# Recurrent memory cell, rotary attention and routed expert block over image tokens

A Trainium2 kernel in raw Bass, and a series of changes to it. Each change is traced through the code, then its result is given.

The kernel takes 32 images of 38 tokens, held as 16 pairs, through token embedding, a recurrent scan, a cell output projection, rotary attention and a routed expert layer. In `cell_output_stage` the pairs go in four groups of four: the sync queue loads `o`, the scalar engine takes `tanh`, and the vector engine forms `a` and `cell`. The tensor engine then transposes `cell` and multiplies it by `wo`, and the vector engine adds the product to `h_all` and normalises it into `xh_all` and `xn`. A second transpose and a scaled copy write `xnT`. Each engine runs its own program, and counting semaphores such as `a_ready`, `c_ready`, `ct_out` and `y_done` order every write of a buffer against its readers.

## The inputs

The reference program's inputs, by name, type and shape:

~~~text
x: float32 [32, 3, 96, 96]
cls_tok: float32 [1, 1, 256]
L0_tok_W: float32 [768, 256]
L0_tok_b: float32 [256]
L0_tok_cls_token: float32 [1, 1, 256]
L0_tok_pos_embedding: float32 [1, 37, 256]
L0_tok_gamma: float32 [256]
L0_tok_beta: float32 [256]
L0_attn_W_in: float32 [256, 256]
L0_attn_W_k: float32 [256, 256]
L0_attn_W_v: float32 [256, 256]
L0_attn_W_q: float32 [256, 256]
L0_attn_W_beta: float32 [256, 256]
L0_attn_b_beta: float32 [8, 32]
L0_attn_W_out: float32 [256, 256]
L0_ffn_wq: float32 [256, 256]
L0_ffn_wk: float32 [256, 256]
L0_ffn_wv: float32 [256, 256]
L0_ffn_wo: float32 [256, 256]
L0_ffn_w_router: float32 [256, 8]
L0_ffn_wg: float32 [8, 256, 704]
L0_ffn_wu: float32 [8, 256, 704]
L0_ffn_wd: float32 [8, 704, 256]
L0_ffn_g1: float32 [256]
L0_ffn_g2: float32 [256]
~~~

## The kernel

This version passes the check below. Parts that the changes do not touch are left out, as marked.

~~~python
from contextlib import ExitStack
import concourse.bass as bass
from concourse import mybir
from concourse.alu_op_type import AluOpType as ALU
ACT = mybir.ActivationFunctionType
AX = mybir.AxisListType
F32 = mybir.dt.float32
BF16 = mybir.dt.bfloat16
ds = bass.ds
P = 128
IMAGES = 32
PATCHES = 36
T = PATCHES + 2
E = 256
EC = E // P
DPATCH = 768
DC = DPATCH // P
PAIRS = IMAGES // 2
SLOT = 64
TOKENS = IMAGES * T
NH_CELL, NCELL = 8, 32
B4 = P // NCELL
B8 = IMAGES // B4
CHUNK = B8 * T
HEADS, DH = 16, 16
HG = HEADS // EC
EXPERTS = 8
HID = 704
TOPK = 2
TILES = (TOKENS * TOPK + EXPERTS * (P - 1)) // P
PARTS = 3
EPS_LN = 1e-5
EPS_RMS = 1e-6
class Mem:
# ... lines 35 to 42 left out
    def sb(self, name, shape, dt=F32):
        return self.stack.enter_context(self.nc.sbuf_tensor(name, shape, dt))
    def sem(self, name):
        return self.nc.alloc_semaphore(f"{self.stage}_{name}")
def pair_columns(ap, p, n=1):
    return ap[:, :, ds(p * 2 * T, 2 * T * n)].rearrange("q c (i t) -> q c i t", t=T)
def tokens_stage(nc, d, ps, h_all, zT, ident):
    GROUP = 4
    GROUPS = PAIRS // GROUP
    with Mem(nc, "tokens") as m:
# ... lines 53 to 72 left out
        def _(sp):
            sp.dma_start(w[:], d["tok_W"]).then_inc(w_in, 16)
            for s in range(GROUP):
                sp.dma_start(xt[:, s], d["xT"][s]).then_inc(x_in[s], 16)
            for t, src in ((pos, "t_pos"), (bias, "t_bias"), (gamma, "t_gamma"), (beta, "t_beta")):
                sp.dma_start(t[:], d[src]).then_inc(tab_in, 16)
            sp.dma_start(ident[:], d["ident"]).then_inc(tab_in, 16)
            with sp.Fori(1, GROUPS) as g:
                for s in range(GROUP):
                    sp.wait_ge(proj_done, GROUP * g + (s + 1 - GROUP))
                    sp.dma_start(xt[:, s], d["xT"][ds(GROUP * g + s, 1)].rearrange("a p c n -> (a p) c n")
                                 ).then_inc(x_in[s], 16)
        @block.tensor
        def _(pe):
# ... lines 87 to 94 left out
            def turn(g, first):
                for s in range(GROUP):
# ... lines 97 to 101 left out
                    mm.then_inc(zt_done, 1)
            pe.wait_ge(w_in, 16)
            project(0, True)
            pe.wait_ge(tab_in, 80)
# ... lines 106 to 112 left out
        def _(dve):
            dve.wait_ge(tab_in, 80)
            dve.tensor_tensor(add[:], pos[:], bias[:], ALU.add).then_inc(add_ready, 1)
            dve.wait_ge(add_ready, 1)
            def alone(sem, value):
                dve.wait_ge(add_ready, 1)
                dve.wait_ge(sem, value)
            def inverse_deviation(k, g, source, st_ready, ready):
                alone(st_ready, GROUP * g + GROUP)
# ... lines 122 to 128 left out
            def group(g, first):
                for s in range(GROUP):
                    dve.wait_ge(proj_done, GROUP * g + s + 1)
                    dve.tensor_tensor(row(h_all, GROUP * g + s), ps[:, s, 0:E], add[:], ALU.add).then_inc(h_ready, 1)
                alone(h_ready, GROUP * g + GROUP)
                for s in range(GROUP):
                    dve.bn_stats(stats[:, s], row(h_all, GROUP * g + s)).then_inc(stats_ready, 1)
                inverse_deviation(0, g, stats, stats_ready, mv_ready)
                for s in range(GROUP):
# ... lines 138 to 142 left out
                for s in range(GROUP):
                    dve.wait_ge(g_ready, GROUP * g + s + 1)
                    dve.tensor_tensor(row(h_all, GROUP * g + s), n2[:, s], beta[:], ALU.add).then_inc(h0_ready, 1)
                alone(h0_ready, GROUP * g + GROUP)
                for s in range(GROUP):
                    dve.bn_stats(stats2[:, s], row(h_all, GROUP * g + s)).then_inc(stats2_ready, 1)
                inverse_deviation(1, g, stats2, stats2_ready, mv2_ready)
                for s in range(GROUP):
# ... lines 151 to 158 left out
        def _(act):
            def deviations(g):
                for k in range(2):
                    act.wait_ge(ve_ready, 2 * g + k + 1)
                    act.activation(sd[:, k], ve[:, k], ACT.Sqrt).then_inc(sd_ready, 1)
            def copy_out(g):
                for s in range(GROUP):
                    act.wait_ge(zt_done, GROUP * g + s + 1)
                    src = ps[:, GROUP + s, 0:E].rearrange("q (c i t) -> q c i t", c=EC, i=2)
                    for c in range(EC):
                        cp = act.activation(pair_columns(zT, GROUP * g + s)[:, c], src[:, c, :, 0:T], ACT.Copy)
                    cp.then_inc(zt_out, 1)
            deviations(0)
            with act.Fori(1, GROUPS) as g:
                deviations(g)
                copy_out(g - 1)
            copy_out(GROUPS - 1)
def projections_stage(nc, d, ps, zT, kn, qn, v_rows):
    TILES = -(-TOKENS // P)
    NV = 2 * E
    with Mem(nc, "projections") as m:
# ... lines 180 to 203 left out
        def _(sp):
            for t, src in ((wi, "W_in"), (wk, "W_k"), (wq, "W_q"), (wvb, "W_vb"), (bb, "b_beta"), (ones, "block_ones")):
                sp.dma_start(t[:], d[src]).then_inc(wts_in, 16)
            for h4 in range(B4):
                for b4 in range(B4):
                    if h4 == 0 and b4 == 0:
                        sp.wait_ge(qc_ready, len(cells))
                    sp.dma_start(qn[32 * b4:32 * b4 + 32, h4::B4, :], qT[32 * h4:32 * h4 + 32, :, cols(b4)]
                                 ).then_inc(turned, 16)
            sp.wait_ge(k_ready, 1)
            for h4 in range(B4):
                for b4 in range(B4):
                    sp.dma_start(kn[32 * b4:32 * b4 + 32, h4::B4, :], kT[32 * h4:32 * h4 + 32, :, cols(b4)]
                                 ).then_inc(turned, 16)
            for i in range(TILES):
                rows = min(P, TOKENS - i * P)
                sp.wait_ge(p2_ready, i + 1)
                sp.dma_start(v_rows[i * P:i * P + rows, :], parts[0:rows, i % 2].rearrange("p a n -> p (a n)")
                             ).then_inc(rows_out[i % 2], 16)
            sp.wait_ge(turned, 16 * 2 * B4 * B4)
            sp.wait_ge(rows_out[0], 16 * ((TILES + 1) // 2))
            sp.wait_ge(rows_out[1], 16 * (TILES // 2))
# ... lines 226 to 263 left out
        def _(act):
# ... lines 265 to 268 left out
            for j, (n, c) in enumerate(cells):
                act.wait_ge(mm_done, j + 1)
                if j >= 2:
                    act.wait_ge(xp2_ready, j - 1)
                act.activation(half[:, j % 2], ps[:, j % 2, 0:CHUNK], ACT.Tanh, scale=0.5).then_inc(th_ready, 1)
            for j, (n, c) in enumerate(cells):
                act.wait_ge(q_done, j + 1)
# ... lines 276 to 285 left out
            for i in range(TILES):
                rows = min(P, TOKENS - i * P)
                s = i % 2
                act.wait_ge(bx_ready, i + 1)
                act.activation(vb[0:rows, s, E:], vb[0:rows, s, E:], ACT.Tanh, scale=0.5).then_inc(bt_ready, 1)
                act.wait_ge(b_ready, i + 1)
                act.wait_ge(v_ready, i + 1)
# ... lines 293 to 298 left out
        def _(dve):
            for j, (n, c) in enumerate(cells):
                dve.wait_ge(th_ready, j + 1)
                dve.scalar_tensor_tensor(out=xpT[:, c, cols(n)], in0=half[:, j % 2], scalar=1.0,
                                         in1=ps[:, j % 2, 0:CHUNK], op0=ALU.add, op1=ALU.mult).then_inc(xp2_ready, 1)
# ... lines 304 to 327 left out
def scan_stage(nc, d, ps, kn, qn, v_rows, o_rows):
    HALF = B8 // 2
    N = HALF * E
    LAST = T - 1
    with Mem(nc, "scan") as m:
        S = [m.sb(f"state{a}", [P, N]) for a in range(2)]
# ... lines 334 to 345 left out
        beta_done, beta_ready, v1_done, o_out = (m.sem(n) for n in ("beta_done", "beta_ready", "v1_done", "o_out"))
        row_in, stored = ([m.sem(f"{n}{s}") for s in range(2)] for n in ("row_in", "stored"))
        zeroed, row_zeroed, const_in = m.sem("zeroed"), m.sem("row_zeroed"), m.sem("const_in")
        block = m.stack.enter_context(nc.Block())
        def st(ap):
            return ap.rearrange("q (b h i) -> q b h i", b=HALF, h=NH_CELL)
        def vec(ap, t, a):
            v = ap[:].rearrange("q h (b t) -> q b h t", t=T)[:, HALF * a:HALF * a + HALF, :, ds(t, 1)]
            return v.broadcast_to([P, HALF, NH_CELL, NCELL])
        def D(a):
            return ps[:, 2 * a:2 * a + 2, :].rearrange("q n (b h i) -> q (n b) h i", h=NH_CELL, i=NCELL)
        def cycles(eng, cycle, first=4, last=LAST + 1):
            for c in range(first):
                cycle(c, c % 2)
            with eng.Fori(first // 2, LAST // 2) as i:
                for s in range(2):
                    cycle(2 * i + s, s, i)
# ... lines 363 to 365 left out
        def _(sp):
            for t, src in ((sel, "part_rows_to_block"), (neg, "minus_block_ones"), (osel, "block_sum_to_row")):
                sp.dma_start(t[:], d[src]).then_inc(const_in, 16)
            rows = v_rows.rearrange("(g b t) (a n) -> a g b t n", g=B4, t=T, a=PARTS)
            def load(t, s):
                for a in range(PARTS):
                    sp.dma_start(vrow[B4 * a:B4 * a + B4, s].rearrange("q b k m -> q b (k m)"),
                                 rows[a][:, :, ds(t, 1), :].rearrange("g b t n -> g b (t n)")).then_inc(row_in[s], 16)
            def store(t, s):
                for k in range(4):
                    sp.dma_start(o_rows.rearrange("(g k b) t n -> k g b t n", g=B4, k=4)[k][:, :, ds(t, 1), :]
                                 .rearrange("g b t n -> g b (t n)"), obuf[4 * k:4 * k + 4, s]).then_inc(stored[s], 16)
            sp.wait_ge(row_zeroed, 1)
            load(0, 0)
            load(1, 1)
            def cycle(c, s, i=None):
                if i is not None or c >= 2:
                    sp.wait_ge(o_out, c - 1)
                    store(c - 2, s)
                if i is not None or c + 2 <= LAST:
                    sp.wait_ge(v1_done, c + 1)
                    load(c + 2, s)
            cycles(sp, cycle, last=LAST + 2)
            for s in range(2):
                sp.wait_ge(stored[s], 16 * 4 * (T // 2))
        @block.gpsimd
        def _(pool):
            def cycle(c, s, i=None):
                for a in range(2):
                    pool.wait_ge(beta_ready, 2 * c + 1 + a)
                    if i is None and c == 0:
                        pool.wait_ge(zeroed, 2)
                    else:
                        pool.wait_ge(s_ready[a], c)
                    pool.tensor_tensor(Tb[a][:], bsb[a][:], S[a][:], ALU.mult).then_inc(t_ready[a], 1)
            cycles(pool, cycle, last=LAST)
        @block.scalar
        def _(act):
# ... lines 404 to 408 left out
            def tanh(a, n):
                act.wait_ge(a_ready[a], n)
                act.activation(S[a][:], Tb[a][:], ACT.Tanh).then_inc(s_ready[a], 1)
            def cycle(c, s, i=None):
                if i is not None or c >= 2:
                    act.wait_ge(o_done[1], c - 1)
                    if i is not None or c >= 4:
                        stores = (c // 2 if i is None else i) - 1
                        act.wait_ge(stored[s], 64 * stores)
                    act.activation(obuf[:, s].rearrange("q b m -> q (b m)"), ps[0:16, 6 + s, :], ACT.Copy
# ... lines 419 to 424 left out
                if i is not None or c < LAST:
                    beta_copy(0, c + 1, False)
            beta_copy(0, 0, True)
            cycles(act, cycle, last=LAST + 2)
        @block.vector
        def _(dve):
# ... lines 431 to 433 left out
            for a in range(2):
                dve.memset(S[a][:], 0.0).then_inc(zeroed, 1)
            dve.wait_ge(zeroed, 2)
            def s_kn(a, c, first):
                if not first:
# ... lines 439 to 466 left out
        def _(pe):
            pe.wait_ge(const_in, 48)
            def rows(kind, a, s, bank, more):
                for n in range(2):
                    b = HALF * a + 2 * n
                    mm = pe.matmul(ps[:, bank + n, :].rearrange("q (b m) -> q b m", b=2), sel[:],
                                   vrow[:, s, b:b + 2, kind, :], start=True, stop=not more)
                return mm
            def sums(a):
                for n in range(2):
                    mm = pe.matmul(ps[:, 2 * a + n, :], neg[:], Pb[a][:, 512 * n:512 * n + 512], start=False, stop=True)
                mm.then_inc(r_done[a], 1)
            def outs(a, s):
# ... lines 480 to 484 left out
            def cycle(c, s, i=None):
                front, back = i is not None or c <= LAST, i is not None or c >= 1
                if front:
                    pe.wait_ge(p_ready[0], c + 1)
                    sums(0)
                    pe.wait_ge(beta_ready, 2 * c + 1)
                    rows(1, 1, s, 4, False).then_inc(beta_done, 1)
                if back:
                    pe.wait_ge(q_ready[0], c)
                    if i is not None or c >= 3:
                        pe.wait_ge(o_out, c - 2)
                    outs(0, 1 - s)
                if front:
                    if back:
                        pe.wait_ge(a_ready[1], c)
                    rows(0, 1, s, 2, True).then_inc(v1_done, 1)
                if i is not None or c < LAST:
                    passes = (c + 1) // 2 if i is None else i + s
                    pe.wait_ge(row_in[1 - s], 48 * passes + 48)
                    pe.wait_ge(a_ready[0], c + 1)
                    rows(0, 0, 1 - s, 0, True)
                    pe.wait_ge(beta_ready, 2 * c + 2)
                    rows(1, 0, 1 - s, 4, False).then_inc(beta_done, 1)
                if front:
                    pe.wait_ge(p_ready[1], c + 1)
                    sums(1)
                if back:
                    pe.wait_ge(q_ready[1], c)
                    outs(1, 1 - s)
            pe.wait_ge(row_in[0], 48)
            rows(1, 0, 0, 4, False).then_inc(beta_done, 1)
            rows(0, 0, 0, 0, True)
            cycles(pe, cycle)
def row(ap, p):
    return ap[:, ds(p, 1), :].rearrange("q a e -> q (a e)")
def ring(eng, step, count=PAIRS):
    for s in range(2):
        step(s, s, True)
    with eng.Fori(1, count // 2) as i:
        for s in range(2):
            step(2 * i + s, s, False)
def cell_output_stage(nc, d, ps, o_pad, h_all, xh_all, xnT, ident, wd, w_late, x_slots):
    GROUP = 4
    GROUPS = PAIRS // GROUP
    CT, Y, XT = 0, 2, 6
    with Mem(nc, "cell_output") as m:
        wo = m.sb("w_out_t", [P, EC, E])
        g1 = m.sb("g1_cols", [P, EC])
        o = m.sb("o_tile", [P, GROUP, E])
        th, a = m.sb("o_tanh", [P, GROUP, E]), m.sb("o_gate", [P, GROUP, E])
        cell = m.sb("cell", [P, GROUP, E])
        cellT = m.sb("cellT", [P, GROUP, E])
        stats, mv = m.sb("h1_stats", [P, GROUP, 6]), m.sb("h1_mv", [P, GROUP, 2])
        ve, sd, rs, vr, ms, rm, rr = (m.sb(n, [P, GROUP]) for n in (
            "h1_ve", "h1_sd", "h1_rs", "h1_vr", "xh_ms", "xh_rms", "xh_rrms"))
        xn = m.sb("xn", [P, GROUP, E])
        zero = m.sb("empty_slot", [P, E])
        (w_in, zeroed, zero_ready, emptied, th_ready, a_ready, c_ready, ct_done, ct_out, y_done, h_ready, st_ready,
         mv_ready, ve_ready, sd_ready, rs_ready, xh_ready, vr_ready, ms_ready, rm_ready, rr_ready, xn_ready, xt_done,
         xt_out) = (
            m.sem(n) for n in (
                "w_in", "zeroed", "zero_ready", "emptied", "th_ready", "a_ready", "c_ready", "ct_done", "ct_out",
                "y_done", "h_ready", "st_ready", "mv_ready", "ve_ready", "sd_ready", "rs_ready", "xh_ready",
                "vr_ready", "ms_ready", "rm_ready", "rr_ready", "xn_ready", "xt_done", "xt_out"))
        o_in = [m.sem(f"o_in{s}") for s in range(GROUP)]
        block = m.stack.enter_context(nc.Block())
        def bank(first_bank, s):
            return ps[:, first_bank + s % 2, 0:E]
        @block.sync
        def _(sp):
            sp.wait_ge(zeroed, 1)
            def load(g, first):
                for s in range(GROUP):
                    if not first:
                        sp.wait_ge(c_ready, GROUP * g + (s + 1 - GROUP))
                    for k in range(2):
                        sp.dma_start(o[SLOT * k:SLOT * k + T, s],
                                     o_pad[ds(2 * GROUP * g + 2 * s + k, 1)].rearrange("a t m -> (a t) m")
                                     ).then_inc(o_in[s], 16)
            load(0, True)
            sp.dma_start(wo[:], d["W_out"]).then_inc(w_in, 16)
            sp.dma_start(g1[:], d["g1"]).then_inc(w_in, 16)
            with sp.Fori(1, GROUPS) as g:
                load(g, False)
            sp.dma_start(wd[:], d["wd"]).then_inc(w_late, 16)
            sp.wait_ge(zero_ready, 1)
            sp.dma_start(x_slots.rearrange("(n q) e -> q n e", q=P),
                         zero[:].rearrange("q (a e) -> q a e", a=1).broadcast_to([P, TILES, E])).then_inc(emptied, 16)
            sp.wait_ge(emptied, 16)
        @block.scalar
        def _(act):
            def tanh(g, first):
                for s in range(GROUP):
                    act.wait_ge(o_in[s], 32 * g + 32)
                    if not first:
                        act.wait_ge(a_ready, GROUP * g + (s + 1 - GROUP))
                    act.activation(th[:, s], o[:, s], ACT.Tanh, scale=0.5).then_inc(th_ready, 1)
            def copy_cell(g, first):
                for s in range(GROUP):
                    act.wait_ge(ct_done, GROUP * g + s + 1)
                    if not first:
                        act.wait_ge(y_done, GROUP * g + (s + 1 - GROUP))
                    act.activation(cellT[:, s], bank(CT, s), ACT.Copy).then_inc(ct_out, 1)
            def copy_xn(g):
                for s in range(GROUP):
                    act.wait_ge(xt_done, GROUP * g + s + 1)
                    src = bank(XT, s).rearrange("q (c i t) -> q c i t", c=EC, i=2)
                    for c in range(EC):
                        cp = act.activation(pair_columns(xnT, GROUP * g + s)[:, c], src[:, c, :, 0:T], ACT.Copy,
                                            scale=g1[:, c:c + 1])
                    cp.then_inc(xt_out, 1)
            def roots(g):
                act.wait_ge(ve_ready, g + 1)
                act.activation(sd[:], ve[:], ACT.Sqrt).then_inc(sd_ready, 1)
                act.wait_ge(ms_ready, g + 1)
                act.activation(rm[:], ms[:], ACT.Sqrt).then_inc(rm_ready, 1)
            act.wait_ge(w_in, 32)
            tanh(0, True)
            tanh(1, False)
            copy_cell(0, True)
            roots(0)
            with act.Fori(1, GROUPS - 1) as g:
                tanh(g + 1, False)
                copy_cell(g, False)
                copy_xn(g - 1)
                roots(g)
            copy_cell(GROUPS - 1, False)
            copy_xn(GROUPS - 2)
            roots(GROUPS - 1)
            copy_xn(GROUPS - 1)
        @block.tensor
        def _(pe):
            def turn(g, first):
                for s in range(GROUP):
                    pe.wait_ge(c_ready, GROUP * g + s + 1)
                    if not first or s >= 2:
                        pe.wait_ge(ct_out, GROUP * g + s - 1)
                    for c in range(EC):
                        mm = pe.transpose(bank(CT, s)[:, c * P:(c + 1) * P], cell[:, s, c * P:(c + 1) * P], ident[:])
                    mm.then_inc(ct_done, 1)
            def product(g, first):
                for s in range(GROUP):
                    pe.wait_ge(ct_out, GROUP * g + s + 1)
                    if not first:
                        pe.wait_ge(h_ready, GROUP * g + (s + 1 - GROUP))
                    for c in range(EC):
                        mm = pe.matmul(ps[:, Y + s, 0:E], cellT[:, s, c * P:(c + 1) * P], wo[:, c, :],
                                       start=(c == 0), stop=(c == EC - 1))
                    mm.then_inc(y_done, 1)
            def turn_xn(g, first):
                for s in range(GROUP):
                    pe.wait_ge(xn_ready, GROUP * g + s + 1)
                    if not first or s >= 2:
                        pe.wait_ge(xt_out, GROUP * g + s - 1)
                    for c in range(EC):
                        mm = pe.transpose(bank(XT, s)[:, c * P:(c + 1) * P], xn[:, s, c * P:(c + 1) * P], ident[:])
                    mm.then_inc(xt_done, 1)
            pe.wait_ge(w_in, 32)
            turn(0, True)
            product(0, True)
            turn(1, False)
            product(1, False)
            turn_xn(0, True)
            with pe.Fori(2, GROUPS) as g:
                turn(g, False)
                product(g, False)
                turn_xn(g - 1, False)
            turn_xn(GROUPS - 1, False)
        @block.vector
        def _(dve):
            dve.memset(o[:].rearrange("q a e -> q (a e)"), 0.0).then_inc(zeroed, 1)
            dve.memset(zero[:], 0.0).then_inc(zero_ready, 1)
            def alone(sem, value):
                dve.wait_ge(zero_ready, 1)
                dve.wait_ge(sem, value)
            def front(g, first):
                for s in range(GROUP):
                    dve.wait_ge(th_ready, GROUP * g + s + 1)
                    dve.scalar_tensor_tensor(out=a[:, s], in0=th[:, s], scalar=1.0, in1=o[:, s], op0=ALU.add,
                                             op1=ALU.mult).then_inc(a_ready, 1)
                for s in range(GROUP):
                    dve.wait_ge(a_ready, GROUP * g + s + 1)
                    if not first:
                        dve.wait_ge(ct_done, GROUP * g + (s + 1 - GROUP))
                    dve.scalar_tensor_tensor(out=cell[:, s], in0=a[:, s], scalar=0.5, in1=o[:, s], op0=ALU.mult,
                                             op1=ALU.mult).then_inc(c_ready, 1)
            def back(g, first):
                for s in range(GROUP):
                    dve.wait_ge(y_done, GROUP * g + s + 1)
                    dve.tensor_tensor(row(h_all, GROUP * g + s), ps[:, Y + s, 0:E], row(h_all, GROUP * g + s), ALU.add
                                      ).then_inc(h_ready, 1)
                alone(h_ready, GROUP * g + GROUP)
                for s in range(GROUP):
                    dve.bn_stats(stats[:, s], row(h_all, GROUP * g + s)).then_inc(st_ready, 1)
                alone(st_ready, GROUP * g + GROUP)
                for s in range(GROUP):
                    dve.bn_aggr(mv[:, s], stats[:, s]).then_inc(mv_ready, 1)
                dve.wait_ge(mv_ready, GROUP * g + GROUP)
                dve.tensor_scalar(ve[:], mv[:, :, 1], EPS_LN, None, ALU.add).then_inc(ve_ready, 1)
                dve.wait_ge(sd_ready, g + 1)
                dve.reciprocal(rs[:], sd[:]).then_inc(rs_ready, 1)
                dve.wait_ge(rs_ready, g + 1)
                dve.tensor_tensor(vr[:], mv[:, :, 1], rs[:], ALU.mult).then_inc(vr_ready, 1)
                dve.wait_ge(vr_ready, 2 * g + 1)
                dve.tensor_tensor(vr[:], vr[:], rs[:], ALU.mult).then_inc(vr_ready, 1)
                dve.wait_ge(vr_ready, 2 * g + 2)
                dve.tensor_scalar(ms[:], vr[:], EPS_RMS, None, ALU.add).then_inc(ms_ready, 1)
                for s in range(GROUP):
                    dve.tensor_scalar(row(xh_all, GROUP * g + s), row(h_all, GROUP * g + s), mv[:, s, 0:1],
                                      rs[:, s:s + 1], ALU.subtract, ALU.mult).then_inc(xh_ready, 1)
                dve.wait_ge(rm_ready, g + 1)
                dve.reciprocal(rr[:], rm[:]).then_inc(rr_ready, 1)
                dve.wait_ge(rr_ready, g + 1)
                for s in range(GROUP):
                    dve.wait_ge(xh_ready, GROUP * g + s + 1)
                    if not first:
                        dve.wait_ge(xt_done, GROUP * g + (s + 1 - GROUP))
                    dve.tensor_scalar(xn[:, s], row(xh_all, GROUP * g + s), rr[:, s:s + 1], None, ALU.mult
                                      ).then_inc(xn_ready, 1)
            front(0, True)
            front(1, False)
            back(0, True)
            with dve.Fori(1, GROUPS - 1) as g:
                front(g + 1, False)
                back(g, False)
            back(GROUPS - 1, False)
def rotary_stage(nc, d, ps, xnT, qr, kr):
    NW = CHUNK
    cells = [(n, c) for n in range(TOKENS // NW) for c in range(EC)]
    with Mem(nc, "rotary") as m:
        w = m.sb("w_rope", [P, 4, EC, E])
        cos, sin = m.sb("cos", [P, T]), m.sb("sin", [P, T])
        t1, t2 = m.sb("rope_cos", [P, 2, 2, NW]), m.sb("rope_sin", [P, 2, 2, NW])
        w_in, mm_done, t1_ready, t2_ready, r_ready = (m.sem(n) for n in (
            "w_in", "mm_done", "t1_ready", "t2_ready", "r_ready"))
        block = m.stack.enter_context(nc.Block())
        @block.sync
        def _(sp):
            for k, src in enumerate(("wq", "wk", "wq_perm", "wk_perm")):
                sp.dma_start(w[:, k], d[src]).then_inc(w_in, 16)
            sp.dma_start(cos[:], d["cos"]).then_inc(w_in, 16)
            sp.dma_start(sin[:], d["sin"]).then_inc(w_in, 16)
        @block.tensor
        def _(pe):
            pe.wait_ge(w_in, 96)
            for j, (n, c) in enumerate(cells):
                if j >= 2:
                    pe.wait_ge(t2_ready, 2 * j - 2)
                for k in range(4):
                    for e in range(EC):
                        mm = pe.matmul(ps[:, 4 * (j % 2) + k, 0:NW], w[:, k, e, c * P:(c + 1) * P],
                                       xnT[:, e, n * NW:(n + 1) * NW], start=(e == 0), stop=(e == EC - 1))
                mm.then_inc(mm_done, 1)
        @block.vector
        def _(dve):
            dve.wait_ge(w_in, 96)
            def tab(t):
                return t[:].rearrange("q (a t) -> q a t", a=1).broadcast_to([P, NW // T, T])
            for j, (n, c) in enumerate(cells):
                dve.wait_ge(mm_done, j + 1)
                if j >= 2:
                    dve.wait_ge(r_ready, 2 * j - 2)
                for k in range(2):
                    for t, table, bank, ready in ((t1, cos, k, t1_ready), (t2, sin, 2 + k, t2_ready)):
                        dve.tensor_tensor(t[:, j % 2, k].rearrange("q (a t) -> q a t", t=T),
                                          ps[:, 4 * (j % 2) + bank, 0:NW].rearrange("q (a t) -> q a t", t=T),
                                          tab(table), ALU.mult).then_inc(ready, 1)
        @block.gpsimd
        def _(pool):
            for j, (n, c) in enumerate(cells):
                for k, dst in enumerate((qr, kr)):
                    pool.wait_ge(t1_ready, 2 * j + k + 1)
                    pool.wait_ge(t2_ready, 2 * j + k + 1)
                    pool.tensor_tensor(dst[:, c, n * NW:(n + 1) * NW], t1[:, j % 2, k], t2[:, j % 2, k], ALU.add
                                       ).then_inc(r_ready, 1)
            pool.wait_ge(r_ready, 2 * len(cells))
def attention_stage(nc, d, ps, xnT, qr, kr, h_all, xh_all, ss, ident):
    W = HG * T
    with Mem(nc, "attention") as m:
        wv, wo = m.sb("wv", [P, EC, E]), m.sb("wo", [P, EC, E])
        causal = m.sb("causal", [P, T])
        hmask = m.sb("head_mask", [P, HG])
        q = m.sb("q_pair", [P, 2, EC, P])
        x = m.sb("xn_pair", [P, 2, EC, 2, 2, SLOT])
        km = m.sb("k_masked", [P, 2, EC, 2, HG, T])
        v2 = m.sb("v_blocks", [P, 2, 2, HEADS // 2, 2, DH])
        sc = m.sb("scores", [P, 2, HEADS, T])
        pr = m.sb("probs", [P, 2, HEADS, SLOT])
        pt = m.sb("probs_t", [P, 2, HEADS // 2, P])
        mx, sm, ri = m.sb("max", [P, 2, HEADS]), m.sb("sum", [P, 2, HEADS]), m.sb("inv_sum", [P, 2, HEADS])
        at = m.sb("attn", [P, 2, E])
        atT = m.sb("attnT", [P, 2, E])
        junk = m.sb("hh_squares", [P, E])
        emptied = m.sem("emptied")
        (c_in, zeroed, x_ready, q_ready, k_ready, v_done, v_out, s_done, sc_ready, mx_ready, sub_ready, p_ready,
         sum_ready, ri_ready, pt_done, pt_out, pv_done, at_ready, at_done, at_out, wo_done, hh_ready, r_ready,
         ss_ready) = (m.sem(n) for n in (
            "c_in", "zeroed", "x_ready", "q_ready", "k_ready", "v_done", "v_out", "s_done", "sc_ready", "mx_ready",
            "sub_ready", "p_ready", "sum_ready", "ri_ready", "pt_done", "pt_out", "pv_done", "at_ready", "at_done",
            "at_out", "wo_done", "hh_ready", "r_ready", "ss_ready"))
        block = m.stack.enter_context(nc.Block())
        PT, SC, VB, PV, AT, WO = 0, 2, 4, 5, 6, 7
        def cycles(eng, cycle):
            for c in range(4):
                cycle(c, c % 2, False)
            with eng.Fori(2, PAIRS // 2) as i:
                for s in range(2):
                    cycle(2 * i + s, s, True)
            cycle(PAIRS, 0, False)
            cycle(PAIRS + 1, 1, False)
# ... lines 795 to 797 left out
        def _(sp):
            for t, src in ((wv, "wv"), (wo, "wo"), (causal, "causal"), (hmask, "head_mask")):
                sp.dma_start(t[:], d[src]).then_inc(c_in, 16)
        @block.gpsimd
        def _(pool):
            pool.memset(x[:].rearrange("q s c i k t -> q (s c i k t)"), 0.0).then_inc(emptied, 1)
            pool.memset(q[:].rearrange("q s c n -> q (s c n)"), 0.0).then_inc(emptied, 1)
            pool.wait_ge(c_in, 64)
            pool.wait_ge(emptied, 2)
            def prepare(p, s, first):
                if not first:
                    pool.wait_ge(v_done, p - 1)
                for k in range(2):
                    cp = pool.tensor_copy(x[:, s, :, :, k, 0:T], pair_columns(xnT, p))
                cp.then_inc(x_ready, 1)
                if not first:
                    pool.wait_ge(s_done, p - 1)
                pool.tensor_copy(q[:, s].rearrange("q c (i t) -> q c i t", i=2)[:, :, :, 0:T], pair_columns(qr, p)).then_inc(q_ready, 1)
                for c in range(EC):
                    for k in range(2):
                        keys = kr[:, c, ds(2 * T * p + T * k, T)].rearrange("q (a t) -> q a t", a=1)
                        mask = hmask[:].rearrange("q (h a) -> q h a", a=1)
                        mul = pool.tensor_tensor(km[:, s, c, k], keys.broadcast_to([P, HG, T]),
                                                 mask.broadcast_to([P, HG, T]), ALU.mult)
                mul.then_inc(k_ready, 1)
            ring(pool, prepare)
# ... lines 824 to 880 left out
        def _(act):
            def cycle(c, s, loop):
# ... lines 883 to 891 left out
                if has(c, loop, 0):
# ... lines 893 to 895 left out
                    else:
                        act.wait_ge(zeroed, 2)
                    for k in range(2):
                        rows = slice(SLOT * k, SLOT * k + SLOT)
# ... lines 900 to 903 left out
                    if loop or c > 1:
                        act.wait_ge(pt_done, c - 1)
                        act.wait_ge(sum_ready, c - 1)
                    act.activation(pr[:, s, :, 0:T], sc[:, s], ACT.Exp, scale=float(DH) ** -0.5).then_inc(p_ready, 1)
                if has(c, loop, 2):
                    act.wait_ge(hh_ready, c - 1)
# ... lines 910 to 916 left out
        def _(dve):
            dve.memset(v2[:].rearrange("q s i h a e -> q (s i h a e)"), 0.0).then_inc(zeroed, 1)
            dve.memset(pr[:].rearrange("q s h k -> q (s h k)"), 0.0).then_inc(zeroed, 1)
            dve.wait_ge(c_in, 64)
            def per_head(t, s, n):
                return t[:, s].rearrange("q (h a) -> q h a", a=1).broadcast_to([P, HEADS, n])
            def cycle(c, s, loop):
# ... lines 924 to 951 left out
                if has(c, loop, 2):
                    p = c - 2
                    dve.wait_ge(wo_done, c - 1)
                    dve.tensor_tensor(row(xh_all, p), ps[:, WO, 0:E], row(xh_all, p), ALU.add).then_inc(hh_ready, 1)
                    dve.wait_ge(hh_ready, c - 1)
                    dve.tensor_tensor(row(h_all, p), row(xh_all, p), row(h_all, p), ALU.add).then_inc(r_ready, 1)
            cycles(dve, cycle)
            dve.wait_ge(r_ready, PAIRS)
def router_stage(nc, d, ps, h_all, xh_all, ss, wg, wu, w_in, slot_hi, slot_lo, w_hi, w_lo, tile_expert, x_slots, ident):
    with Mem(nc, "router") as m:
        wr = m.sb("w_router", [P, EC, EXPERTS])
# ... lines 963 to 987 left out
        def _(sp):
            for t, src in ((wr, "w_router"), (g2, "g2_rows"), (before, "rows_before"), (allones, "all_ones"),
                           (valid, "valid_rows"), (off, "off_slots"), (starts, "tile_starts"), (index, "tile_index")):
                sp.dma_start(t[:], d[src]).then_inc(c_in, 16)
            for e in range(EXPERTS):
                for t, src in ((wg, "wg"), (wu, "wu")):
                    sp.dma_start(t[:, e], d[src][e]).then_inc(w_in, 16)
        @block.gpsimd
        def _(pool):
            pool.wait_ge(slots_ready, 2)
            for p in range(PAIRS):
                for slot in (slot_hi, slot_lo):
                    pool.indirect_dma_start(x_slots, bass.IndirectOffsetOnAxis(ap=slot[:, p:p + 1], axis=0),
                                            xh_all[:, p, :], None, bounds_check=TILES * P - 1, oob_is_err=False
                                            ).then_inc(scattered, 16)
            pool.wait_ge(scattered, 16 * 2 * PAIRS)
        @block.tensor
        def _(pe):
            pe.wait_ge(c_in, 128)
            def turn(p, s, first):
                pe.wait_ge(xf_ready, p + 1)
                if not first:
                    pe.wait_ge(xt_out, p - 1)
                for c in range(EC):
                    mm = pe.transpose(ps[:, s, c * P:(c + 1) * P], xf[:, s, c * P:(c + 1) * P], ident[:])
                mm.then_inc(xt_done, 1)
                pe.wait_ge(xt_out, p + 1)
                if not first:
                    pe.wait_ge(l_ready, p - 1)
                for c in range(EC):
                    mm = pe.matmul(ps[:, 2 + s, 0:EXPERTS], xp[:, s, c, :], wr[:, c, :], start=(c == 0), stop=(c == EC - 1))
                mm.then_inc(l_done, 1)
            ring(pe, turn)
            pe.wait_ge(chosen_ready, 1)
            moving = chosen[:].rearrange("q p e -> q (p e)")
            pe.matmul(ps[:, 4, 0:P], before[:], moving, start=True, stop=True).then_inc(rank_done, 1)
            pe.matmul(ps[:, 5, 0:P], allones[:], moving, start=True, stop=True).then_inc(rank_done, 1)
        @block.scalar
        def _(act):
            act.wait_ge(ms_ready, 1)
            act.activation(rm[:], ms[:], ACT.Sqrt).then_inc(rm_ready, 1)
            def out(p, s, first):
                act.wait_ge(xt_done, p + 1)
                if not first:
                    act.wait_ge(l_done, p - 1)
                act.activation(xp[:, s].rearrange("q c n -> q (c n)"), ps[:, s, 0:E], ACT.Copy).then_inc(xt_out, 1)
            ring(act, out)
            act.wait_ge(chain, 2)
            act.activation(pb[:], lg[:], ACT.Exp).then_inc(e_ready, 1)
        @block.vector
        def _(dve):
# ... lines 1039 to 1054 left out
            def logits(p, s):
                dve.tensor_scalar(row(xh_all, p), xf[:, s], 1.0, None, ALU.mult).then_inc(xs_ready, 1)
                dve.wait_ge(l_done, p + 1)
                dve.tensor_scalar(row(lg, p), ps[:, 2 + s, 0:EXPERTS], 1.0, None, ALU.mult).then_inc(l_ready, 1)
            scaled(0, 0, True)
            scaled(1, 1, True)
# ... lines 1061 to 1135 left out
def experts_stage(nc, d, ps, wg, wu, wd, w_in, tile_expert, x_slots, y_slots, ident):
    HALF = HID // 2
    FULL = HID // P
    TAIL = HID - FULL * P
    G, U, HT, XT, Y = 0, 2, 4, 6, 7
    with Mem(nc, "experts") as m:
# ... lines 1142 to 1161 left out
        def _(sp):
            for s in range(2):
                sp.dma_start(x[:, s], tile(x_slots, s)).then_inc(x_in[s], 16)
            def cycle(c, s, loop):
                if loop or c + 2 < TILES:
                    sp.wait_ge(xt_done, c + 1)
                    sp.dma_start(x[:, s], tile(x_slots, c + 2)).then_inc(x_in[s], 16)
                if loop or c >= 1:
                    sp.wait_ge(y_ready, c)
                    sp.dma_start(tile(y_slots, c - 1), y[:, 1 - s]).then_inc(y_out[1 - s], 16)
            cycles(sp, cycle)
            for s in range(2):
                sp.wait_ge(y_out[s], 16 * (TILES // 2))
        @block.tensor
        def _(pe):
# ... lines 1177 to 1183 left out
            def cycle(c, s, loop):
# ... lines 1185 to 1205 left out
                if loop or 1 <= c:
# ... lines 1207 to 1215 left out
                    mm.then_inc(y_done, 1)
            pe.wait_ge(w_in, 16 * (2 * EXPERTS + 1))
            turn_x(0, 0, 1)
            c_half = [None]
# ... lines 1220 to 1286 left out
def combine_stage(nc, h_all, slot_hi, slot_lo, w_hi, w_lo, y_slots, out):
    RING = 4
    GROUP = 4
    with Mem(nc, "combine") as m:
# ... lines 1291 to 1296 left out
        def _(pool):
            pool.wait_ge(zeroed, 1)
            for p in range(PAIRS):
                if p >= RING:
                    pool.wait_ge(added[1], p - RING + 1)
                for k, slot in enumerate((slot_hi, slot_lo)):
                    pool.indirect_dma_start(y[:, k, p % RING], None, y_slots,
                                            bass.IndirectOffsetOnAxis(ap=slot[:, p:p + 1], axis=0),
                                            bounds_check=TILES * P - 1, oob_is_err=False).then_inc(y_in[p % RING], 16)
        @block.vector
        def _(dve):
            dve.memset(y[:].rearrange("q k s e -> q (k s e)"), 0.0).then_inc(zeroed, 1)
            for p in range(PAIRS):
                dve.wait_ge(y_in[p % RING], 32 * (p // RING) + 32)
                for k, w in enumerate((w_hi, w_lo)):
                    if k:
                        dve.wait_ge(added[0], p + 1)
                    dve.scalar_tensor_tensor(out=h_all[:, p], in0=y[:, k, p % RING], scalar=w[:, p:p + 1],
                                             in1=h_all[:, p], op0=ALU.mult, op1=ALU.add).then_inc(added[k], 1)
        @block.sync
        def _(sp):
            rows = out.rearrange("(p i t) e -> i t p e", i=2, t=T)
            for p in range(0, PAIRS, GROUP):
                sp.wait_ge(added[1], p + GROUP)
                for k in range(2):
                    sp.dma_start(rows[k][:, p:p + GROUP], h_all[SLOT * k:SLOT * k + T, p:p + GROUP]
                                 ).then_inc(stored, 16)
            sp.wait_ge(stored, 16 * 2 * PAIRS // GROUP)
def build(nc, d, out):
    v_rows = nc.dram_tensor("v_rows", (TOKENS, PARTS * 2 * E), BF16).ap()
    o_rows = nc.dram_tensor("o_rows", (IMAGES, T, E), F32).ap()
    x_slots = nc.dram_tensor("x_slots", (TILES * P, E), F32).ap()
    y_slots = nc.dram_tensor("y_slots", (TILES * P, E), F32).ap()
    with nc.psum_tensor("ps", [P, 8, 512], F32) as ps, Mem(nc) as m:
# ... lines 1331 to 1422 left out
def kernel(**inputs):
# ... lines 1424 to 1429 left out
    d = {k: nc.dram_tensor(f"in_{k}", v.shape, mybir.dt.from_np(v.dtype), kind="ExternalInput").ap()
         for k, v in arrays.items()}
    out = nc.dram_tensor("out_0", (TOKENS, E), F32, kind="ExternalOutput").ap()
# ... lines 1433 to 1436 left out
~~~

## The check

Each version is built for the chip and then run in the instruction-level simulator with its race detector on. The run must end, and the outputs must be finite and agree with the reference within bounds. A version can fail by a data race (a PSUM bank conflict among them), a semaphore race, a deadlock, NaN or inf, wrong values, a read of memory that it has not written, or a refusal by the build. The simulator fills memory that was never written with NaN and refuses most reads of bytes that still belong to an earlier tile.

## Change 1, to the kernel above

~~~diff
--- before.py
+++ after.py
@@ -530,7 +530,7 @@
     with Mem(nc, "cell_output") as m:
         wo = m.sb("w_out_t", [P, EC, E])
         g1 = m.sb("g1_cols", [P, EC])
-        o = m.sb("o_tile", [P, GROUP, E])
+        o = m.sb("o_all", [P, PAIRS, E])
         th, a = m.sb("o_tanh", [P, GROUP, E]), m.sb("o_gate", [P, GROUP, E])
         cell = m.sb("cell", [P, GROUP, E])
         cellT = m.sb("cellT", [P, GROUP, E])
@@ -546,26 +546,21 @@
                 "w_in", "zeroed", "zero_ready", "emptied", "th_ready", "a_ready", "c_ready", "ct_done", "ct_out",
                 "y_done", "h_ready", "st_ready", "mv_ready", "ve_ready", "sd_ready", "rs_ready", "xh_ready",
                 "vr_ready", "ms_ready", "rm_ready", "rr_ready", "xn_ready", "xt_done", "xt_out"))
-        o_in = [m.sem(f"o_in{s}") for s in range(GROUP)]
+        o_in = m.sem("o_in")
         block = m.stack.enter_context(nc.Block())
         def bank(first_bank, s):
             return ps[:, first_bank + s % 2, 0:E]
         @block.sync
         def _(sp):
-            sp.wait_ge(zeroed, 1)
-            def load(g, first):
-                for s in range(GROUP):
-                    if not first:
-                        sp.wait_ge(c_ready, GROUP * g + (s + 1 - GROUP))
-                    for k in range(2):
-                        sp.dma_start(o[SLOT * k:SLOT * k + T, s],
-                                     o_pad[ds(2 * GROUP * g + 2 * s + k, 1)].rearrange("a t m -> (a t) m")
-                                     ).then_inc(o_in[s], 16)
-            load(0, True)
-            sp.dma_start(wo[:], d["W_out"]).then_inc(w_in, 16)
-            sp.dma_start(g1[:], d["g1"]).then_inc(w_in, 16)
-            with sp.Fori(1, GROUPS) as g:
-                load(g, False)
+            images = o_pad.rearrange("(p k) t m -> k t p m", k=2)
+            for g in range(GROUPS):
+                sp.wait_ge(zeroed, g + 1)
+                for k in range(2):
+                    sp.dma_start(o[SLOT * k:SLOT * k + T, g * GROUP:(g + 1) * GROUP],
+                                 images[k][:, g * GROUP:(g + 1) * GROUP]).then_inc(o_in, 16)
+                if g == 0:
+                    sp.dma_start(wo[:], d["W_out"]).then_inc(w_in, 16)
+                    sp.dma_start(g1[:], d["g1"]).then_inc(w_in, 16)
             sp.dma_start(wd[:], d["wd"]).then_inc(w_late, 16)
             sp.wait_ge(zero_ready, 1)
             sp.dma_start(x_slots.rearrange("(n q) e -> q n e", q=P),
@@ -574,11 +569,11 @@
         @block.scalar
         def _(act):
             def tanh(g, first):
-                for s in range(GROUP):
-                    act.wait_ge(o_in[s], 32 * g + 32)
+                act.wait_ge(o_in, 32 * GROUPS if not first else 32)
+                for s in range(GROUP):
                     if not first:
                         act.wait_ge(a_ready, GROUP * g + (s + 1 - GROUP))
-                    act.activation(th[:, s], o[:, s], ACT.Tanh, scale=0.5).then_inc(th_ready, 1)
+                    act.activation(th[:, s], row(o, GROUP * g + s), ACT.Tanh, scale=0.5).then_inc(th_ready, 1)
             def copy_cell(g, first):
                 for s in range(GROUP):
                     act.wait_ge(ct_done, GROUP * g + s + 1)
@@ -598,17 +593,17 @@
                 act.activation(sd[:], ve[:], ACT.Sqrt).then_inc(sd_ready, 1)
                 act.wait_ge(ms_ready, g + 1)
                 act.activation(rm[:], ms[:], ACT.Sqrt).then_inc(rm_ready, 1)
-            act.wait_ge(w_in, 32)
             tanh(0, True)
             tanh(1, False)
             copy_cell(0, True)
+            copy_cell(1, False)
             roots(0)
+            act.wait_ge(w_in, 32)
             with act.Fori(1, GROUPS - 1) as g:
                 tanh(g + 1, False)
-                copy_cell(g, False)
                 copy_xn(g - 1)
+                copy_cell(g + 1, False)
                 roots(g)
-            copy_cell(GROUPS - 1, False)
             copy_xn(GROUPS - 2)
             roots(GROUPS - 1)
             copy_xn(GROUPS - 1)
@@ -652,7 +647,8 @@
             turn_xn(GROUPS - 1, False)
         @block.vector
         def _(dve):
-            dve.memset(o[:].rearrange("q a e -> q (a e)"), 0.0).then_inc(zeroed, 1)
+            for g in range(GROUPS):
+                dve.memset(o[:, g * GROUP:(g + 1) * GROUP].rearrange("q a e -> q (a e)"), 0.0).then_inc(zeroed, 1)
             dve.memset(zero[:], 0.0).then_inc(zero_ready, 1)
             def alone(sem, value):
                 dve.wait_ge(zero_ready, 1)
@@ -660,13 +656,13 @@
             def front(g, first):
                 for s in range(GROUP):
                     dve.wait_ge(th_ready, GROUP * g + s + 1)
-                    dve.scalar_tensor_tensor(out=a[:, s], in0=th[:, s], scalar=1.0, in1=o[:, s], op0=ALU.add,
+                    dve.scalar_tensor_tensor(out=a[:, s], in0=th[:, s], scalar=1.0, in1=row(o, GROUP * g + s), op0=ALU.add,
                                              op1=ALU.mult).then_inc(a_ready, 1)
                 for s in range(GROUP):
                     dve.wait_ge(a_ready, GROUP * g + s + 1)
                     if not first:
                         dve.wait_ge(ct_done, GROUP * g + (s + 1 - GROUP))
-                    dve.scalar_tensor_tensor(out=cell[:, s], in0=a[:, s], scalar=0.5, in1=o[:, s], op0=ALU.mult,
+                    dve.scalar_tensor_tensor(out=cell[:, s], in0=a[:, s], scalar=0.5, in1=row(o, GROUP * g + s), op0=ALU.mult,
                                              op1=ALU.mult).then_inc(c_ready, 1)
             def back(g, first):
                 for s in range(GROUP):
~~~

The change loads all of `o` into one `PAIRS`-wide buffer, counted by a single `o_in`, and has the scalar engine run `copy_cell` a group earlier and wait on `w_in` later. Two things are to be checked: whether `o_in` at 32 means that both loads of group 0 have landed, and whether every read of `a` is ordered before `front` of the next group overwrites it.

The sync queue issues eight loads, two per group, each with `.then_inc(o_in, 16)`. Between groups it waits only on `zeroed`, which the vector engine's memsets raise without waiting for any load, so later groups' loads can be in flight beside group 0's. The Trainium skill's DMA page says that two DMAs in flight on one semaphore can fill the count for each other. By its rule a 38-partition load from this queue uses 2 engines, and the other 14 of its 16 counts are written at issue: three issued loads give 42. The wait for 32 in `tanh(0, True)` can pass on later groups' increments while group 0's rows are still missing. The semaphore races.

`a[:, s]` is read by the `cell` product and rewritten in the next `front` behind `th_ready`. That `tanh` waits on `a_ready` and `o_in`, and the loads no longer wait on `c_ready`, so in `front(1, False)` no semaphore orders this overwrite either. It needs `th_ready` of group 1, which follows the scalar engine's opening wait on `o_in`, so the semaphore fault is met first.

Verdict: it fails with a semaphore race.

Result: the version failed with a semaphore race.

~~~text
SemaphoreRace: Activation (I-1989) waits for semaphore $125 cell_output_o_in >= 32, which can be met by SP (I-1969) (incremented it to 16), SP (I-1970) (incremented it to 32) and also by SP (I-1977) (incremented it to 80), SP (I-1978) (incremented it to 96): on hardware the wait may pass after either.
~~~

## Change 2, to the kernel above

This one passes the check and is taken as given; a later change starts from it.

~~~diff
--- before.py
+++ after.py
@@ -598,7 +598,6 @@
                 act.activation(sd[:], ve[:], ACT.Sqrt).then_inc(sd_ready, 1)
                 act.wait_ge(ms_ready, g + 1)
                 act.activation(rm[:], ms[:], ACT.Sqrt).then_inc(rm_ready, 1)
-            act.wait_ge(w_in, 32)
             tanh(0, True)
             tanh(1, False)
             copy_cell(0, True)
~~~

## Change 3, on top of change 2

~~~diff
--- before.py
+++ after.py
@@ -530,7 +530,7 @@
     with Mem(nc, "cell_output") as m:
         wo = m.sb("w_out_t", [P, EC, E])
         g1 = m.sb("g1_cols", [P, EC])
-        o = m.sb("o_tile", [P, GROUP, E])
+        o = m.sb("o_all", [P, PAIRS, E])
         th, a = m.sb("o_tanh", [P, GROUP, E]), m.sb("o_gate", [P, GROUP, E])
         cell = m.sb("cell", [P, GROUP, E])
         cellT = m.sb("cellT", [P, GROUP, E])
@@ -546,26 +546,21 @@
                 "w_in", "zeroed", "zero_ready", "emptied", "th_ready", "a_ready", "c_ready", "ct_done", "ct_out",
                 "y_done", "h_ready", "st_ready", "mv_ready", "ve_ready", "sd_ready", "rs_ready", "xh_ready",
                 "vr_ready", "ms_ready", "rm_ready", "rr_ready", "xn_ready", "xt_done", "xt_out"))
-        o_in = [m.sem(f"o_in{s}") for s in range(GROUP)]
+        o_in = [m.sem("o_in_first"), m.sem("o_in_rest")]
         block = m.stack.enter_context(nc.Block())
         def bank(first_bank, s):
             return ps[:, first_bank + s % 2, 0:E]
         @block.sync
         def _(sp):
-            sp.wait_ge(zeroed, 1)
-            def load(g, first):
-                for s in range(GROUP):
-                    if not first:
-                        sp.wait_ge(c_ready, GROUP * g + (s + 1 - GROUP))
-                    for k in range(2):
-                        sp.dma_start(o[SLOT * k:SLOT * k + T, s],
-                                     o_pad[ds(2 * GROUP * g + 2 * s + k, 1)].rearrange("a t m -> (a t) m")
-                                     ).then_inc(o_in[s], 16)
-            load(0, True)
-            sp.dma_start(wo[:], d["W_out"]).then_inc(w_in, 16)
-            sp.dma_start(g1[:], d["g1"]).then_inc(w_in, 16)
-            with sp.Fori(1, GROUPS) as g:
-                load(g, False)
+            images = o_pad.rearrange("(p k) t m -> k t p m", k=2)
+            for g in range(GROUPS):
+                sp.wait_ge(zeroed, g + 1)
+                for k in range(2):
+                    sp.dma_start(o[SLOT * k:SLOT * k + T, g * GROUP:(g + 1) * GROUP],
+                                 images[k][:, g * GROUP:(g + 1) * GROUP]).then_inc(o_in[min(g, 1)], 16)
+                if g == 0:
+                    sp.dma_start(wo[:], d["W_out"]).then_inc(w_in, 16)
+                    sp.dma_start(g1[:], d["g1"]).then_inc(w_in, 16)
             sp.dma_start(wd[:], d["wd"]).then_inc(w_late, 16)
             sp.wait_ge(zero_ready, 1)
             sp.dma_start(x_slots.rearrange("(n q) e -> q n e", q=P),
@@ -574,11 +569,11 @@
         @block.scalar
         def _(act):
             def tanh(g, first):
-                for s in range(GROUP):
-                    act.wait_ge(o_in[s], 32 * g + 32)
+                act.wait_ge(o_in[0 if first else 1], 32 if first else 32 * (GROUPS - 1))
+                for s in range(GROUP):
                     if not first:
                         act.wait_ge(a_ready, GROUP * g + (s + 1 - GROUP))
-                    act.activation(th[:, s], o[:, s], ACT.Tanh, scale=0.5).then_inc(th_ready, 1)
+                    act.activation(th[:, s], row(o, GROUP * g + s), ACT.Tanh, scale=0.5).then_inc(th_ready, 1)
             def copy_cell(g, first):
                 for s in range(GROUP):
                     act.wait_ge(ct_done, GROUP * g + s + 1)
@@ -651,7 +646,8 @@
             turn_xn(GROUPS - 1, False)
         @block.vector
         def _(dve):
-            dve.memset(o[:].rearrange("q a e -> q (a e)"), 0.0).then_inc(zeroed, 1)
+            for g in range(GROUPS):
+                dve.memset(o[:, g * GROUP:(g + 1) * GROUP].rearrange("q a e -> q (a e)"), 0.0).then_inc(zeroed, 1)
             dve.memset(zero[:], 0.0).then_inc(zero_ready, 1)
             def alone(sem, value):
                 dve.wait_ge(zero_ready, 1)
@@ -659,13 +655,15 @@
             def front(g, first):
                 for s in range(GROUP):
                     dve.wait_ge(th_ready, GROUP * g + s + 1)
-                    dve.scalar_tensor_tensor(out=a[:, s], in0=th[:, s], scalar=1.0, in1=o[:, s], op0=ALU.add,
+                    if not first:
+                        dve.wait_ge(c_ready, GROUP * g + (s + 1 - GROUP))
+                    dve.scalar_tensor_tensor(out=a[:, s], in0=th[:, s], scalar=1.0, in1=row(o, GROUP * g + s), op0=ALU.add,
                                              op1=ALU.mult).then_inc(a_ready, 1)
                 for s in range(GROUP):
                     dve.wait_ge(a_ready, GROUP * g + s + 1)
                     if not first:
                         dve.wait_ge(ct_done, GROUP * g + (s + 1 - GROUP))
-                    dve.scalar_tensor_tensor(out=cell[:, s], in0=a[:, s], scalar=0.5, in1=o[:, s], op0=ALU.mult,
+                    dve.scalar_tensor_tensor(out=cell[:, s], in0=a[:, s], scalar=0.5, in1=row(o, GROUP * g + s), op0=ALU.mult,
                                              op1=ALU.mult).then_inc(c_ready, 1)
             def back(g, first):
                 for s in range(GROUP):
~~~

The change loads `o` whole into a `PAIRS`-wide buffer, counts group 0 and the other groups on separate semaphores, and adds a `c_ready` wait in `front`. Two things are to be checked: whether the `o_in` values awaited in `tanh` are reached only once the rows it reads have landed, and whether `a` and `th` are overwritten only after their earlier readers have finished.

Group 0's two loads add 16 each to `o_in[0]`, 32 in all, and `tanh(0, True)` waits for 32. Groups 1 to 3 add six times 16, or 96, to `o_in[1]`, and every other `tanh` waits for `32 * (GROUPS - 1)`, which is 96. Each awaited value is the semaphore's whole total, so no subset of the loads reaches it. Each load follows `sp.wait_ge(zeroed, g + 1)`, so the memset of its rows is done, and `row(o, GROUP * g + s)` is written by no later load. The rows have landed when they are read.

`th[:, s]` is read only where `a[:, s]` is formed. `tanh` of group g waits for `a_ready` at 4(g-1)+s+1, the count of that reader one group back. `a[:, s]` is read only by the `cell` product of its slot. `front` of group g waits for `c_ready` at 4(g-1)+s+1 before it rewrites the slot; that increment stands earlier in the vector engine's own program, so it can be met. Both overwrites follow their readers.

Verdict: it passes the check.

Result: the version passed the check.

## Change 4, on top of change 3

~~~diff
--- before.py
+++ after.py
@@ -596,13 +596,14 @@
             tanh(0, True)
             tanh(1, False)
             copy_cell(0, True)
+            copy_cell(1, False)
             roots(0)
+            act.wait_ge(w_in, 32)
             with act.Fori(1, GROUPS - 1) as g:
                 tanh(g + 1, False)
-                copy_cell(g, False)
                 copy_xn(g - 1)
+                copy_cell(g + 1, False)
                 roots(g)
-            copy_cell(GROUPS - 1, False)
             copy_xn(GROUPS - 2)
             roots(GROUPS - 1)
             copy_xn(GROUPS - 1)
@@ -663,7 +664,7 @@
                     dve.wait_ge(a_ready, GROUP * g + s + 1)
                     if not first:
                         dve.wait_ge(ct_done, GROUP * g + (s + 1 - GROUP))
-                    dve.scalar_tensor_tensor(out=cell[:, s], in0=a[:, s], scalar=0.5, in1=row(o, GROUP * g + s), op0=ALU.mult,
+                    dve.scalar_tensor_tensor(out=cell[:, s], in0=a[:, s], scalar=0.5, in1=o[:, s], op0=ALU.mult,
                                              op1=ALU.mult).then_inc(c_ready, 1)
             def back(g, first):
                 for s in range(GROUP):
~~~

The change has the scalar engine run `copy_cell` one group earlier, adds a `w_in` wait before its loop, and writes the second `o` operand in `front` as `o[:, s]`. Two things are to be checked: whether the engines' waits can all be met with `copy_cell(g + 1)` ahead of `roots(g)`, and whether the `cell` product reads the same pair's rows of `o` as `a` was made from.

In the loop `copy_cell(g + 1)` needs `ct_done` from `turn(g + 1)` and `y_done` from `product(g)`. On the tensor engine `turn(g + 1)` follows `turn_xn(g - 1)`, whose banks are drained by `copy_xn(g - 1)`, placed ahead of the copy. Its `c_ready` comes from `front(g + 1)`, which the vector engine runs before `back(g)`, and only `back(g)` needs `roots(g)`. `copy_cell(1, False)` likewise needs only `front(1)`, `turn(1)`, `product(0)` and earlier copies. The waits can be met.

`o` has `PAIRS`, that is 16, rows per partition. `a[:, s]` is formed with `in1=row(o, GROUP * g + s)`, pair 4g+s. The product now reads `in1=o[:, s]`, where s runs 0 to 3 in every group. For group 0 the two agree. For pair 4, with g=1 and s=0, `a` made from row 4 is multiplied by row 0. Twelve of the sixteen pairs get another pair's factor. Those rows have landed and are stable, so nothing is unordered; `product` and `back` carry the bad `cell` into `h_all`, and the values come out wrong.

Verdict: it gives wrong values.

Result: the version gave wrong values.

~~~text
output 0 (32, 38, 256): relative error 1.169e+00 (under 2e-2 is asked for); farthest at (23, 23, 102): 297.8661193847656 for -8.773686408996582
~~~
